# A change to a kernel

A Trainium2 kernel in raw Bass. Each change is traced through the code before it is run; then its result is given, and at the end why.

## The inputs

The reference program's inputs, by name, type and shape:

~~~text
L0_attn_x: float32 [16, 256, 128]
L0_attn_mask: int32 [4, 256]
L0_attn_Wq: float32 [128, 128]
L0_attn_bq: float32 [128]
L0_attn_Wk: float32 [128, 128]
L0_attn_bk: float32 [128]
L0_attn_Wv: float32 [128, 128]
L0_attn_bv: float32 [128]
L0_attn_Wo: float32 [128, 128]
L0_attn_bo: float32 [128]
L0_ffn_w_router: float32 [16, 128]
L0_ffn_gate_up_proj: float32 [16, 128, 512]
L0_ffn_down_proj: float32 [16, 256, 128]
L0_ffn_w_gate: float32 [256, 128]
L0_ffn_w_up: float32 [256, 128]
L0_ffn_w_down: float32 [128, 256]
~~~

## The kernel

This version passes the check below. Parts that the changes do not touch are left out, as marked.

~~~python
from contextlib import ExitStack
import concourse.bass as bass
from concourse import mybir
F32 = mybir.dt.float32
BF16 = mybir.dt.bfloat16
I32 = mybir.dt.int32
U32 = mybir.dt.uint32
ALU = mybir.AluOpType
ACT = mybir.ActivationFunctionType
AX = mybir.AxisListType.X
P = 128
EPS = 1e-5
EPS_DEN = 1e-6
RSQRT_MAGIC = float(0x5F3759DF)
def live(index, count):
    return not isinstance(index, int) or 0 <= index < count
def at_least(eng, sem, count):
    if not isinstance(count, int) or count > 0:
        eng.wait_ge(sem, count)
def run_steps(eng, body, first, lo, hi, last, unroll, ring):
    assert (hi - lo) % unroll == 0 and unroll % ring == 0
    for s in range(first, last):
        body(s, s % ring)
def run_quads(eng, body, first, lo, hi, last):
    assert (hi - lo) % 2 == 0
    for q in range(first, last):
        for k in range(4):
            body(q, k, q % 2)
def tiles(first, count=1):
    return bass.ds(first, count) if not isinstance(first, int) else slice(first, first + count)
def flat(ap):
    return ap.rearrange("p a b -> p (a b)")
class Series:
    def __init__(self, eng, sem, base):
        self.eng, self.sem, self.count = eng, sem, base
    def done(self, ins):
        ins.then_inc(self.sem, 1)
        self.count = self.count + 1
    def wait(self):
        at_least(self.eng, self.sem, self.count)
# ... lines 41 to 46 left out
    yield series.done(fused(out=ve, in0=sq_even, scalar=width * EPS, in1=sq_odd, op0=ALU.add, op1=ALU.add))
    series.wait()
    yield series.done(fused(out=t, in0=t, scalar=0.25, in1=t, op0=ALU.mult, op1=ALU.mult))
    yield series.done(tensor(mean2, mean_even, mean_odd, ALU.add))
    series.wait()
    yield series.done(fused(out=ve, in0=ve, scalar=1.0 / width, in1=t, op0=ALU.mult, op1=ALU.add))
# ... lines 53 to 59 left out
    yield series.done(fused(out=t, in0=t, scalar=-10.0 / 3.0, in1=t, op0=ALU.add, op1=ALU.mult))
    series.wait()
    yield series.done(fused(out=y, in0=t, scalar=5.0, in1=y, op0=ALU.add, op1=ALU.mult))
# ... lines 63 to 65 left out
    yield series.done(fused(out=t, in0=t, scalar=-27.0 / 1024.0, in1=ve, op0=ALU.mult, op1=ALU.mult))
    series.wait()
    yield series.done(fused(out=rs, in0=t, scalar=0.5625, in1=y, op0=ALU.add, op1=ALU.mult))
# ... lines 69 to 74 left out
        yield fused(out=nm, in0=mean2, scalar=-0.5, in1=rs, op0=ALU.mult, op1=ALU.mult)
RSTD_STEPS = 13
ALLOC_STEPS = 17
def finish(steps):
    for ins in steps:
        pass
    return ins
def build(nc, x, w_att, b_qkv, bo, w_ffn, gate_up, down, out):
    B, S, D = out.shape
    NH = 16
    HD = D // NH
    E = w_ffn.shape[1] % D
    F = gate_up.shape[1] // (2 * E)
    FC = F // P
    NTOK = B * S
    NT = NTOK // P
    TPB = S // P
    ST = (NTOK + E * (P - 1)) // P
    GT = 4
    NG = NT // GT
    QUADS = -(-ST // 4)
    GD = GT * D
    KVW = NH * HD * HD
    CW = D + NH
    assert D == P and TPB == 2 and NT % GT == 0
    RW = 2 * D + 4
    SCALE, SHIFT, TOKEN = 2 * D, 2 * D + 1, 2 * D + 2
    x_dram = x.rearrange("p (t d) -> p t d", d=D)
    out_rows = out.rearrange("b s d -> (b s) d")
    sorted_rows = nc.dram_tensor("sorted_rows", (ST * P, RW), F32, kind="Internal").ap()
    sorted_tiles = sorted_rows.rearrange("(j p) d -> p j d", p=P)
    cleared_rows = sorted_rows.rearrange("(p j) d -> p j d", p=P)
    with ExitStack() as ctx:
        def sb(name, shape, dt=F32):
            return ctx.enter_context(nc.sbuf_tensor(name, shape, dt))
        def sem(name):
            return ctx.enter_context(nc.semaphore(name))
        col_index = sb("col_index", [P, P])
        row_index = sb("row_index", [P, 1])
        row_start = sb("row_start", [P, 1])
        ident = sb("ident", [P, P])
        upto = sb("upto", [P, P])
        ones = sb("ones", [P, E])
        before_bf = sb("before_bf", [P, P], BF16)
        ones_bf = sb("ones_bf", [P, P], BF16)
        from_last = sb("from_last", [P, E])
        row_index_less = sb("row_index_less", [P, 1])
        head_start = sb("head_start", [P, CW])
        in_head = sb("in_head", [P, CW])
        head_mask = sb("head_mask", [P, CW])
        wait_taker = sb("wait_taker", [P, 1])
        w_qkvo = sb("w_qkvo", [P, 4 * D])
        w_qkv, w_o = w_qkvo[:, 0:3 * D], w_qkvo[:, 3 * D:4 * D]
        w_all = sb("w_ffn", [P, 2 * F + FC * D + E])
        w_g, w_u = w_all[:, 0:F], w_all[:, F:2 * F]
        w_d = w_all[:, 2 * F:2 * F + FC * D].rearrange("p (c d) -> p c d", d=D)
        w_r = w_all[:, 2 * F + FC * D:2 * F + FC * D + E]
        neg_mean = sb("neg_mean", [P, P])
        mean_row = sb("mean_row", [1, P])
        b_row = sb("b_row", [1, 3 * D])
        w_exp = sb("w_exp", [P, E, 2 * F])
        w_exp_down = sb("w_exp_down", [P, E, FC, D])
        bias = sb("bias", [P, D])
        bias_left = sb("bias_left", [P, D])
        bias_part = sb("bias_part", [P, 3, D], BF16)
        bias_rows = sb("bias_rows", [P, D], BF16)
        rows = sb("rows", [P, ST, RW])
        stats = sb("stats", [P, NT, 6])
        rs1 = sb("rs1", [P, NT])
# ... lines 144 to 170 left out
        hT = sb("hT", [P, FC, GD])
# ... lines 172 to 206 left out
        pair = [ctx.enter_context(nc.psum_tensor(f"banks{2 * i}", [P, 1024], F32)) for i in range(4)]
        bank = [pair[i // 2][:, 512 * (i % 2):512 * (i % 2 + 1)] for i in range(8)]
        CHUNKS = [(0, 4), (4, NT)]
        LOADS = [(0, 4), (4, 16), (16, NT)]
# ... lines 211 to 260 left out
        s_h = sem("shared_h")
        s_sh = sem("shared_down")
        s_sh_out = sem("shared_stored")
        s_logit = sem("logits_ready")
        s_top = sem("top_found")
        s_route = sem("routing_steps")
        s_chosen = sem("expert_chosen")
        s_rank = sem("ranks_counted")
        s_alloc = sem("allocation_steps")
        s_slot = sem("slots_ready")
        s_tanh = sem("half_tanh_ready")
        s_score = sem("score_ready")
        s_scale = sem("scales_ready")
        s_scattered = sem("rows_scattered")
        s_tile_rank = sem("tile_ranks_ready")
        s_tile_row = sem("tile_ranks_turned")
        s_experts = sem("tile_experts_ready")
        s_quad = [sem(f"quad_loaded{i}") for i in range(4)]
        s_loaded = sem("slot_quads_loaded")
        s_xs = sem("xs_ready")
        s_xs_t = sem("xs_transposed")
        s_xsT = sem("xsT_ready")
        s_wn = sem("expert_weights_copied")
        s_gue = sem("expert_gate_up")
        s_silue = sem("expert_silu")
        s_he = sem("expert_h_ready")
        s_de = sem("expert_down")
# ... lines 288 to 294 left out
        CH = 6
        Z_READ, S_READ = [2, 1], [3, 2]
        SN = RSTD_STEPS + 1
        EXTRA, MAINS_FROM = 2, 12
        SQ = RSTD_STEPS + 1
        NORM_STEPS = [4, 3, 2, 1]
        ADDED_BY_POOL = 4 * (QUADS - 2)
        ps_qkv = [bank[0], bank[1]]
        ps_s = [pair[1], pair[2]]
        ps_xT, ps_o = bank[6], bank[7]
        ps_t2, ps_r, ps_y2, ps_rank = bank[6], bank[0], bank[1], bank[7]
        ps_g, ps_u = [bank[2], bank[3]], [bank[4], bank[5]]
        ps_gue, ps_ye, ps_xs = [bank[2], bank[3]], [bank[0], bank[1]], bank[6]
        ps_turn = bank[5]
        block = ctx.enter_context(nc.Block())
        @block.sync
        def _(sp):
            sp.dma_start(w_qkvo[:], w_att).then_inc(s_w, 16)
            for c, (t0, t1) in enumerate(LOADS):
                sp.dma_start(rows[:, t0:t1, 0:D], x_dram[:, t0:t1, :]).then_inc(s_x[c], 16)
            sp.dma_start(w_all[:], w_ffn).then_inc(s_w2, 16)
            sp.wait_ge(s_zero, 1)
            for j in range(0, ST, ST - NT):
                n = min(ST - NT, ST - j)
                sp.dma_start(cleared_rows[:, j:j + n, :], rows[:, NT:NT + n, :]).then_inc(s_cleared, 16)
            for e in range(0, E, 4):
                sp.dma_start(w_exp[:, e:e + 4, :],
                             gate_up[:, e * 2 * F:(e + 4) * 2 * F].rearrange("h (e f) -> h e f", f=2 * F)
                             ).then_inc(s_wexp, 16)
                sp.dma_start(w_exp_down[:, e:e + 4, :, :],
                             down[:, e * FC * D:(e + 4) * FC * D].rearrange("f (e c h) -> f e c h", c=FC, h=D)
                             ).then_inc(s_wexp, 16)
            sp.wait_ge(s_scattered, 16 * NT)
            quads = [(q, min(q + 4, ST)) for q in range(0, ST, 4)]
            for n, (j0, j1) in enumerate(quads):
                if n >= 4:
                    sp.wait_ge(s_quad[n % 4], 16 * (n // 4))
                    sp.sem_inc(s_loaded, 1)
                sp.dma_start(rows[:, j0:j1, :], sorted_tiles[:, j0:j1, :]).then_inc(s_quad[n % 4], 16)
            for n in range(len(quads), len(quads) + 4):
                sp.wait_ge(s_quad[n % 4], 16 * (n // 4))
                sp.sem_inc(s_loaded, 1)
        @block.gpsimd
        def _(pool):
            whole = dict(allow_small_or_imprecise_dtypes=True)
            nc.gpsimd.iota(col_index[:], [[1, P]], 0, 0, **whole).then_inc(s_iota, 1)
            nc.gpsimd.iota(row_index[:], [[0, 1]], 0, 1, **whole).then_inc(s_iota, 1)
            nc.gpsimd.iota(row_index_less[:], [[0, 1]], 1 - HD, 1, **whole)
            nc.gpsimd.iota(head_start[:, 0:D].rearrange("p (h d) -> p h d", h=NH), [[HD, NH], [0, HD]], 0, 0, **whole)
            nc.gpsimd.iota(head_start[:, D:CW], [[HD, NH]], 0, 0, **whole).then_inc(s_iota, 1)
            nc.gpsimd.iota(row_start[:], [[0, 1]], 0, P, **whole).then_inc(s_iota, 1)
            nc.gpsimd.memset(bias_rows[:], 0.0).then_inc(s_bias_clear, 1)
            nc.gpsimd.memset(rows[:, NT:ST, :], 0.0).then_inc(s_zero, 1)
            nc.gpsimd.iota(rows[:, 0:NT, TOKEN], [[-P, NT]], NTOK, -1, **whole)
            nc.gpsimd.memset(rows[:, 0:NT, TOKEN + 1], 0.0)
            def step1(t, u):
                pool.wait_ge(s_elu, 2 * (t + 1))
                at_least(pool, s_att, t - 3)
                nc.gpsimd.tensor_tensor(qk[:, u, :], ex[:, u % 2, :], rl[:, u % 2, :], ALU.add).then_inc(s_qk, 1)
                pool.wait_ge(s_qk, t + 1)
                pool.wait_ge(s_v, t + 1)
                at_least(pool, s_s, t - 2)
                k = qk[:, u, D:2 * D].rearrange("p (h o d) -> p h o d", h=NH, o=1).to_broadcast([P, NH, HD, HD])
                v = vv[:, u % 2, 0:D].rearrange("p (h m o) -> p h m o", h=NH, o=1).to_broadcast([P, NH, HD, HD])
                nc.gpsimd.tensor_tensor(kv[:, u, :].rearrange("p (h m d) -> p h m d", h=NH, m=HD),
                                        k, v, ALU.mult).then_inc(s_kv, 1)
            run_steps(pool, step1, 0, 4, 28, NT, 8, 4)
            for g in range(NG):
                u = g % 2
                own = slice(GT * g, GT * (g + 1))
                pool.wait_ge(s_tanh, g + 1)
                nc.gpsimd.tensor_scalar(score[:, u, :], half_tanh[:], 0.5, 0.5,
                                        ALU.mult, ALU.add).then_inc(s_score, 1)
                pool.wait_ge(s_score, g + 1)
                pos = slice(GT * (g + 1), GT * (g + 2))
                nc.gpsimd.tensor_tensor(rows[:, own, SCALE], rstd2[:, 0, pos], score[:, u, :],
                                        ALU.mult).then_inc(s_scale, 1)
                nc.gpsimd.tensor_tensor(rows[:, own, SHIFT], nmean2[:, 0, pos], score[:, u, :],
                                        ALU.mult).then_inc(s_scale, 1)
                pool.wait_ge(s_scale, 2 * g + 2)
                pool.wait_ge(s_sh_out, g + 1)
                pool.wait_ge(s_slot, g + 1)
                if g == 0:
                    pool.wait_ge(s_cleared, 16 * len(range(0, ST, ST - NT)))
                for t in range(GT * g, GT * (g + 1)):
                    nc.gpsimd.indirect_dma_start(
                        out=sorted_rows, out_offset=bass.IndirectOffsetOnAxis(ap=slot_i[:, t:t + 1], axis=0),
                        in_=rows[:, t, :], in_offset=None).then_inc(s_scattered, 16)
            for j in range(ST + 1):
                if j < ADDED_BY_POOL:
                    r = flat(rows[:, j:j + 1, 0:D])
                    pool.wait_ge(s_yn, j + 1)
                    nc.gpsimd.tensor_tensor(r, r, yn[:, j % 4, :], ALU.add).then_inc(s_fin, 1)
                if j > 0:
                    if j <= ADDED_BY_POOL:
                        pool.wait_ge(s_fin, j)
                    else:
                        pool.wait_ge(s_fin_last, j - ADDED_BY_POOL)
                    nc.gpsimd.indirect_dma_start(
                        out=out_rows, out_offset=bass.IndirectOffsetOnAxis(ap=token_i[:, j - 1:j], axis=0),
                        in_=rows[:, j - 1, 0:D], in_offset=None,
                        bounds_check=NTOK - 1, oob_is_err=False).then_inc(s_out, 16)
            pool.wait_ge(s_out, 16 * ST)
        @block.scalar
        def _(act):
            act.dma_start(b_row[:], b_qkv).then_inc(s_b, 16)
            act.dma_start(bias[:], bo.rearrange("(o d) -> o d", o=1).to_broadcast([P, D])).then_inc(s_bias, 16)
            def bias_row(n):
                if n:
                    act.wait_ge(s_bias_left, n)
                nc.scalar.copy(bias_part[:, n, :], (bias_left if n else bias)[:]).then_inc(s_bias_part, 1)
                act.wait_ge(s_bias_part, n + 1)
                row = slice(32 * n, 32 * n + 1)
                nc.scalar.copy(bias_rows[row, :], bias_part[row, n, :]).then_inc(s_bias_rows, 1)
            act.wait_ge(s_bias, 16)
            act.wait_ge(s_bias_clear, 1)
            bias_row(0)
            def step1(t, u):
                if live(t + 4, NT):
                    at = t + 4
                    act.wait_ge(s_norm1, len(CHUNKS) if not isinstance(t, int) else
                                1 + max(c for c, (t0, _) in enumerate(CHUNKS) if t0 <= at))
                    at_least(act, s_xn_t, t + 3)
                    nc.scalar.activation(xn[:, u % 2, :], flat(rows[:, tiles(at), 0:D]), ACT.Identity,
                                         bias=nm1[:, tiles(at)], scale=rs1[:, tiles(at)]).then_inc(s_xn, 1)
                if live(t + 3, NT):
                    act.wait_ge(s_xn_t, t + 4)
                    at_least(act, s_qkv, t + 2)
                    if u % 2 and live(t, NT):
                        act.wait_ge(s_q_t, t + 1)
                    nc.scalar.copy(xnT[:, (u + 3) % 2, :], ps_xT[:, 0:D]).then_inc(s_xnT, 1)
                if t in (-2, 0):
                    bias_row(1 if t else 2)
                if u % 2 and live(t, NT):
                    act.wait_ge(s_q_t, t + 1)
                    at_least(act, s_carried, t - 1)
                    nc.scalar.copy(qT[:], ps_xT[:, D:2 * D]).then_inc(s_qT, 2)
                if live(t - 2, NT):
                    act.wait_ge(s_att_t, t - 1)
                    at_least(act, s_y, t - 2)
                    nc.scalar.copy(attT[:], ps_o[:, 0:D]).then_inc(s_attT, 1)
                if live(t + 2, NT):
                    act.wait_ge(s_qkv, t + 3)
                    at_least(act, s_qk, t + 1)
                    nc.scalar.activation(neg[:, u % 2, :], ps_qkv[u % 2][:, 0:2 * D], ACT.Relu, scale=-1.0).then_inc(s_neg, 1)
                    nc.scalar.activation(rl[:, u % 2, :], ps_qkv[u % 2][:, 0:2 * D], ACT.Relu).then_inc(s_elu, 1)
                    act.wait_ge(s_neg, t + 3)
                    nc.scalar.activation(ex[:, u % 2, :], neg[:, u % 2, :], ACT.Exp, scale=-1.0).then_inc(s_elu, 1)
                    at_least(act, s_kv, t + 1)
                    nc.scalar.copy(vv[:, u % 2, 0:D], ps_qkv[u % 2][:, 2 * D:3 * D]).then_inc(s_v, 1)
                if live(t - 2, NT):
                    act.wait_ge(s_y, t - 1)
                    nc.scalar.copy(flat(rows[:, tiles(t - 2), D:2 * D]), ps_o[:, D:2 * D]).then_inc(s_y_out, 1)
            def step2(s, u):
                if live(s, NG):
                    for f in range(FC):
                        act.wait_ge(s_gu, 2 * s + 1 + f)
                        at_least(act, s_h, 2 * s - 1 + f)
                        nc.scalar.activation(silu_g[:, f, :], ps_g[f][:], ACT.Silu).then_inc(s_silu, 1)
                if live(s + 1, NG):
                    act.wait_ge(s_xm_t, s + 2)
                    at_least(act, s_logit, s)
                    nc.scalar.copy(xmT[:, (u + 1) % 2, :], ps_t2[:]).then_inc(s_xmT, 1)
                if live(s + 3, NG):
                    act.wait_ge(s_norm2, s + 4)
                    for k in range(GT):
                        c = tiles(GT * (s + 3) + k)
                        ins = nc.scalar.activation(
                            ya[:, (u + 1) % 2, k * D:(k + 1) * D], flat(rows[:, c, D:2 * D]),
                            ACT.Identity, bias=nmean2[:, 1, c], scale=rstd2[:, 1, c])
                        if k % 2:
                            ins.then_inc(s_ya, 1)
                if live(s + 2, NG):
                    act.wait_ge(s_norm2, s + 4)
                    at_least(act, s_xm_t, s + 1)
                    for k in range(GT):
                        c = tiles(GT * (s + 3) + k)
                        ins = nc.scalar.activation(
                            xm[:, u % 2, k * D:(k + 1) * D], flat(rows[:, tiles(GT * (s + 2) + k), 0:D]),
                            ACT.Identity, bias=nmean2[:, 0, c], scale=rstd2[:, 0, c])
                    ins.then_inc(s_xm, 1)
                if live(s, NG):
                    act.wait_ge(s_top, s + 1)
                    at_least(act, s_score, s)
                    nc.scalar.activation(half_tanh[:], top[:, u, :], ACT.Tanh, scale=0.5).then_inc(s_tanh, 1)
                    act.wait_ge(s_sh, s + 1)
                    nc.scalar.copy(rows[:, tiles(GT * s, GT), D:2 * D],
                                   ps_y2[:].rearrange("p (t d) -> p t d", d=D)).then_inc(s_sh_out, 1)
            run_steps(act, step1, -4, 4, 28, NT - 2, 8, 4)
            step2(-3, 1)
            step1(NT - 2, 2)
            step1(NT - 1, 3)
            step2(-2, 0)
            step1(NT, 0)
            step1(NT + 1, 1)
            run_steps(act, step2, -1, 1, 5, NG, 2, 2)
            act.wait_ge(s_experts, 1)
            act.wait_ge(s_wexp, 16 * (E // 4) * 2)
            def step3(q, u, parity):
                j = 4 * q + u
                if live(j + 4, ST):
                    e = act.value_load(tile_expert[0:1, tiles(j + 4)], min_val=0, max_val=E - 1)
                    if u == 0:
                        act.wait_ge(s_loaded, q + 2)
                    at_least(act, s_xs_t, j + 3)
                    r = rows[:, tiles(j + 4), :]
                    nc.scalar.activation(xs[:, u % 2, :], flat(r[:, :, 0:D]), ACT.Identity,
                                         bias=flat(r[:, :, SHIFT:SHIFT + 1]),
                                         scale=flat(r[:, :, SCALE:SCALE + 1])).then_inc(s_xs, 1)
                if live(j + 3, ST):
                    act.wait_ge(s_xs_t, j + 4)
                    at_least(act, s_gue, j + 2)
                    nc.scalar.copy(xsT[:, (u + 1) % 2, :], ps_xs[:, 0:D]).then_inc(s_xsT, 1)
                if live(j + 2, ST):
                    act.wait_ge(s_gue, j + 3)
                    at_least(act, s_he, j + 1)
                    nc.scalar.activation(silu_e[:, u % 2, :], ps_gue[u % 2][:, 0:F], ACT.Silu).then_inc(s_silue, 1)
                if live(j + 4, ST):
                    nc.scalar.copy(w_now[:, u % 2, :], flat(w_exp[:, bass.ds(e, 1), :])).then_inc(s_wn, 1)
            run_quads(act, step3, -1, 1, 9, 12)
        @block.vector
        def _(dve):
            setup = Series(dve, s_setup, 0)
            dve.wait_ge(s_iota, 2)
            nc.vector.tensor_scalar(ident[:], col_index[:], row_index[:], None, ALU.is_equal).then_inc(s_const, 1)
            nc.vector.memset(mean_row[:], 1.0 / D)
            nc.vector.memset(neg_mean[:], -1.0 / D).then_inc(s_mean, 1)
            def stats_of(t0, t1):
                for t in range(t0, t1):
                    yield nc.vector.bn_stats(stats[:, t, :], rows[:, t, 0:D])
            def norm_chunk(c, series):
                r = slice(*CHUNKS[c])
                return rstd_steps(nc, series, [stats[:, r, n] for n in range(6)], D,
                                  [scratch1[:, n, r] for n in range(4)], rs1[:, r], nm1[:, r], raised=True)
# ... lines 529 to 549 left out
            def left_of_bias(n):
                dve.wait_ge(s_bias_part, n + 1)
                if n:
                    dve.wait_ge(s_bias_left, n)
                nc.vector.tensor_tensor(bias_left[:], (bias_left if n else bias)[:], bias_part[:, n, :],
                                        ALU.subtract).then_inc(s_bias_left, 1)
# ... lines 556 to 570 left out
            def step1(t, u, others=iter(()), between=3):
                def other(count=between):
                    for _ in range(count):
                        next(others, None)
                multiplied = S_READ[u % 2]
                if live(t, NT):
                    dve.wait_ge(s_z, t + 1)
                    nc.vector.tensor_tensor(zq[:], ps_qkv[u % 2][:, 3 * D:4 * D], qk[:, u, 0:D],
                                            ALU.mult).then_inc(s_chain, 1)
                    other()
                if u % 2 == 0 and live(t, NT):
                    nc.vector.tensor_tensor(carry[:], ps_qkv[0][:, 0:CW], head_mask[:], ALU.mult).then_inc(s_chain, 1)
                    other()
                if live(t - 1, NT):
                    dve.wait_ge(s_chain, CH * (t - 1) + S_READ[1 - u % 2] + 3)
                    nc.vector.reciprocal(rden[:], rden[:]).then_inc(s_recip, 1)
                    other()
                if live(t, NT):
                    dve.wait_ge(s_s, t + 1)
                    nc.vector.tensor_tensor(
                        prod[:].rearrange("p (h m d) -> p h m d", h=NH, m=HD),
                        ps_s[u % 2][:].rearrange("p (h m d) -> p h m d", h=NH, m=HD),
                        qk[:, u, 0:D].rearrange("p (h o d) -> p h o d", h=NH, o=1).to_broadcast([P, NH, HD, HD]),
                        ALU.mult).then_inc(s_chain, 1)
                    other()
                if live(t - 1, NT):
                    dve.wait_ge(s_recip, t)
                    dve.wait_ge(s_chain, CH * t)
                    at_least(dve, s_att_t, t - 2)
                    nc.vector.tensor_tensor(att[:, 1 - u % 2, :].rearrange("p (h m) -> p h m", h=NH),
                                            num[:].rearrange("p (h m) -> p h m", h=NH),
                                            rden[:].rearrange("p (h o) -> p h o", o=1).to_broadcast([P, NH, HD]),
                                            ALU.mult).then_inc(s_att, 1)
                    other()
                if live(t, NT):
                    dve.wait_ge(s_chain, CH * t + Z_READ[u % 2])
                    nc.vector.tensor_reduce(den[:], zq[:].rearrange("p (h d) -> p h d", h=NH), AX,
                                            ALU.add).then_inc(s_chain, 1)
                    other()
                    dve.wait_ge(s_chain, CH * t + multiplied)
                    at_least(dve, s_att, t)
                    nc.vector.tensor_reduce(num[:], prod[:].rearrange("p (n d) -> p n d", d=HD), AX,
                                            ALU.add).then_inc(s_chain, 1)
                    other()
                    dve.wait_ge(s_chain, CH * t + multiplied + 1)
                    if u % 2 == 0:
                        nc.vector.tensor_scalar(rden[:], den[:], EPS_DEN, None, ALU.add).then_inc(s_chain, 1)
                        other()
                    else:
                        dve.wait_ge(s_carried, t + 1)
                        nc.vector.scalar_tensor_tensor(out=rden[:], in0=den[:], scalar=EPS_DEN,
                                                       in1=ps_xT[:, 3 * D:2 * D + CW],
                                                       op0=ALU.add, op1=ALU.add).then_inc(s_chain, 1)
                        other()
                        dve.wait_ge(s_chain, CH * t + multiplied + 2)
                        nc.vector.tensor_tensor(num[:], num[:], ps_xT[:, 2 * D:3 * D], ALU.add).then_inc(s_chain, 1)
                        other()
                other(99)
            def slot_steps(g, u):
# ... lines 630 to 633 left out
                def wide(ap):
                    return ap.rearrange("p (o e) -> p o e", o=1).to_broadcast([P, GT, E])
# ... lines 636 to 650 left out
                sr.wait()
                ends = flat(all_ends[:, tiles(g + 1), :])
                yield sr.done(scalar(ends, given[:], flat(all_ends[:, tiles(g), E - 1:E]), None, ALU.add))
                sr.wait()
                yield sr.done(tensor(shift_new[:], ends, room[:, now, :], ALU.subtract))
# ... lines 656 to 664 left out
                sr.wait()
                yield sr.done(tensor(slot_of[:], slot_of[:], chosen[:, now, :, :], ALU.mult))
                sr.wait()
                yield sr.done(nc.vector.tensor_reduce(slot[:], slot_of[:], AX, ALU.add))
                sr.wait()
                yield nc.vector.tensor_copy(slot_i[:, tiles(GT * g, GT)], slot[:]).then_inc(s_slot, 1)
            def h_and_choice_steps(s, u):
                logits = ps_r[:, 0:GT * E].rearrange("p (k e) -> p k e", e=E)
                def h(f):
                    dve.wait_ge(s_silu, 2 * s + 1 + f)
                    at_least(dve, s_sh, s)
                    return nc.vector.tensor_tensor(hT[:, f, :], silu_g[:, f, :], ps_u[f][:], ALU.mult).then_inc(s_h, 1)
                final = isinstance(s, int) and s == NG - 1
                if not final:
                    yield h(0)
                dve.wait_ge(s_logit, s + 1)
                yield nc.vector.tensor_reduce(top[:, u, :], logits, AX, ALU.max).then_inc(s_top, 1)
                if not final:
                    yield h(1)
                dve.wait_ge(s_top, s + 1)
                yield nc.vector.tensor_tensor(
                    is_top[:], logits, top[:, u, :].rearrange("p (k o) -> p k o", o=1).to_broadcast([P, GT, E]),
                    ALU.is_equal).then_inc(s_route, 1)
                dve.wait_ge(s_route, 3 * s + 1)
                yield nc.vector.tensor_tensor(
                    is_top[:], is_top[:], from_last[:].rearrange("p (o e) -> p o e", o=1).to_broadcast([P, GT, E]),
                    ALU.mult).then_inc(s_route, 1)
                dve.wait_ge(s_route, 3 * s + 2)
                yield nc.vector.tensor_reduce(first_top[:], is_top[:], AX, ALU.max).then_inc(s_route, 1)
                dve.wait_ge(s_route, 3 * s + 3)
                yield nc.vector.tensor_tensor(
                    chosen[:, u, :, :], is_top[:],
                    first_top[:].rearrange("p (k o) -> p k o", o=1).to_broadcast([P, GT, E]),
                    ALU.is_equal).then_inc(s_chosen, 1)
                if final:
                    yield h(0)
                    yield h(1)
            def prepare_steps(s, u):
                norm = Series(dve, s_series2, SN * (s + 3))
                if isinstance(s, int) and s <= 0:
                    dve.wait_ge(s_y_out, NT if s == 0 else GT * (s + 4))
                if live(s + 3, NG):
                    for k in range(GT):
                        ins = nc.vector.bn_stats(stats2[:, 1, k, :], flat(rows[:, tiles(GT * (s + 3) + k), D:2 * D]))
                        if k < GT - 1 or live(s + 2, NG):
                            yield ins
                if live(s + 2, NG):
                    for half in range(2):
                        dve.wait_ge(s_ya, 2 * (s + 2) + 1 + half)
                        xg = rows[:, tiles(GT * (s + 2) + 2 * half, 2), 0:D]
                        yield nc.vector.tensor_tensor(
                            xg, xg, ya[:, u % 2, 2 * half * D:2 * (half + 1) * D].rearrange("p (t d) -> p t d", d=D),
                            ALU.add).then_inc(s_x1, 1)
                    dve.wait_ge(s_x1, 2 * (s + 3))
                    nc.vector.memset(wait_taker[:], 0.0)
                    for k in range(GT):
                        ins = nc.vector.bn_stats(stats2[:, 0, k, :], flat(rows[:, tiles(GT * (s + 2) + k), 0:D]))
                        if k < GT - 1:
                            yield ins
                kinds = slice(0 if live(s + 2, NG) else 1, 2 if live(s + 3, NG) else 1)
                if kinds.start < kinds.stop:
                    norm.done(ins)
                    yield ins
                    c = tiles(GT * (s + 3), GT)
                    steps = rstd_steps(nc, norm, [stats2[:, kinds, :, n] for n in range(6)], D,
                                       [scratch2[:, n, kinds, :] for n in range(4)],
                                       rstd2[:, kinds, c], nmean2[:, kinds, c])
                    for n, ins in enumerate(steps):
                        if n == RSTD_STEPS:
                            ins.then_inc(s_norm2, 1)
                        yield ins
            def step2(s, u):
                slots = slot_steps(s - 1, 1 - u) if live(s - 1, NG) else iter(())
                mains = h_and_choice_steps(s, u) if live(s, NG) else iter(())
                for n, ins in enumerate(prepare_steps(s, u)):
                    for _ in range(EXTRA if n == GT - 1 else 1):
                        next(slots, None)
                    if n >= MAINS_FROM and (n - MAINS_FROM) % 2 == 0:
                        next(mains, None)
                for ins in slots:
                    pass
                for ins in mains:
                    pass
            run_steps(dve, step1, 0, 4, 28, 28, 8, 4)
            step1(NT - 4, 0, prepare_steps(-3, 1))
            step1(NT - 3, 1)
            step1(NT - 2, 2, prepare_steps(-2, 0))
            step1(NT - 1, 3)
            step1(NT, 0)
            run_steps(dve, step2, -1, 1, 5, NG + 1, 2, 2)
            dve.wait_ge(s_slot, NG)
            dve.wait_ge(s_iota, 4)
            setup.done(nc.vector.tensor_scalar(flat(passed[:]), flat(all_ends[:, 1:, :]), row_start[:], None, ALU.is_le))
            setup.wait()
            nc.vector.tensor_reduce(tile_rank[:], flat(passed[:]), AX, ALU.add).then_inc(s_tile_rank, 1)
            dve.wait_ge(s_tile_row, 1)
            setup.done(nc.vector.tensor_copy(tile_expert[:], ps_turn[0:1, 0:P]))
            setup.wait()
            nc.vector.tensor_scalar(tile_expert[:], tile_expert[:], E - 1, None, ALU.bitwise_and).then_inc(s_experts, 1)
            norms3 = {}
            def step3(q, u, parity):
                j = 4 * q + u
                def norm_step(count=1):
                    for _ in range(count):
                        next(norms3["steps"], None)
                if u == 0 and live(q - 1, QUADS):
                    n = min(4, ST - 4 * (q - 1)) if isinstance(q, int) else 4
                    norm = Series(dve, s_series3, SQ * (q - 1))
                    norms3["n"] = n
                    norms3["steps"] = norm_quad(q, n, norm, 1 - parity)
                elif u == 0:
                    norms3["steps"] = iter(())
                if live(j - 8, ST):
                    i = tiles(j - 8)
                    if u == 0:
                        dve.wait_ge(s_series3, SQ * (q - 1))
                    if live(j - 12, ST):
                        dve.wait_ge(s_fin, min(j - 11, ADDED_BY_POOL) if isinstance(j, int) else j - 11)
                    nc.vector.tensor_scalar(yn[:, u, :], flat(rows[:, i, D:2 * D]), rstd3[:, parity, u:u + 1],
                                            nmean3[:, parity, u:u + 1], ALU.mult, ALU.add).then_inc(s_yn, 1)
                if u:
                    norm_step()
                at_least(dve, s_sum, min(j, ST) if isinstance(j, int) else j)
                if live(j + 2, ST):
                    dve.wait_ge(s_silue, j + 3)
                    at_least(dve, s_de, j + 1)
                    nc.vector.tensor_tensor(hT_e[:, u % 2, :], silu_e[:, u % 2, :], ps_gue[u % 2][:, F:2 * F],
                                            ALU.mult).then_inc(s_he, 1)
                if u:
                    norm_step()
                if live(j - 1, ST):
                    nc.vector.bn_stats(stats3[:, (u + 3) % 4, :],
                                       flat(rows[:, tiles(j - 1), D:2 * D])).then_inc(s_stats3, 1)
                norm_step()
                if live(j - 8, ST) and isinstance(j, int) and j - 8 >= ADDED_BY_POOL:
                    dve.wait_ge(s_yn, j - 7)
                    nc.vector.tensor_tensor(flat(rows[:, i, 0:D]), flat(rows[:, i, 0:D]), yn[:, u, :],
                                            ALU.add).then_inc(s_fin_last, 1)
                if live(j, ST):
                    r = flat(rows[:, tiles(j), D:2 * D])
                    dve.wait_ge(s_de, j + 1)
                    nc.vector.tensor_tensor(r, ps_ye[u % 2][:, 0:D], r, ALU.add).then_inc(s_sum, 1)
                norm_step(NORM_STEPS[u])
                if u == 3:
                    norm_step(20)
            def norm_quad(q, n, norm, parity):
                dve.wait_ge(s_stats3, min(4 * q, ST) if isinstance(q, int) else 4 * q)
                for ins in rstd_steps(nc, norm, [stats3[:, 0:n, k] for k in range(6)], D,
                                      [scratch3[:, k, 0:n] for k in range(4)], rstd3[:, parity, 0:n],
                                      nmean3[:, parity, 0:n]):
                    last = ins
                    yield ins
                norm.done(last)
                c = tiles(4 * (q - 1), n)
                yield nc.vector.tensor_scalar(token_i[:, c], rows[:, c, TOKEN], -1.0, float(NTOK),
                                              ALU.mult, ALU.add)
            run_quads(dve, step3, -1, 3, 11, QUADS + 2)
        @block.tensor
        def _(pe):
            def step1(t, u):
                odd = u % 2
                if live(t, NT):
                    pe.wait_ge(s_qk, t + 1)
                    pe.wait_ge(s_v, t + 1)
                    if isinstance(t, int) and t == 0:
                        pe.wait_ge(s_const, 4)
                    ins = nc.tensor.matmul(ps_qkv[u % 2][:, 3 * D:4 * D], upto[:], qk[:, u, D:2 * D],
                                           start=True, stop=True)
                    if not odd:
                        ins = nc.tensor.matmul(ps_qkv[0][:, 0:CW], qk[:, u, D:2 * D], vv[:, 0, :],
                                               start=True, stop=True)
                    ins.then_inc(s_z, 1)
                    pe.wait_ge(s_kv, t + 1)
                    at_least(pe, s_chain, CH * (t - 2) + S_READ[odd])
                    for half in range(2):
                        cols = slice(half * 512, (half + 1) * 512)
                        ins = nc.tensor.matmul(ps_s[u % 2][:, cols], upto[:], kv[:, u, cols], start=True, stop=True)
                    ins.then_inc(s_s, 1)
                if not odd and live(t - 1, NT):
                    pe.wait_ge(s_chain, CH * t)
                if live(t + 3, NT):
                    pe.wait_ge(s_xn, t + 4)
                    at_least(pe, s_xnT, t + 3)
                    nc.tensor.transpose(ps_xT[:, 0:D], xn[:, (u + 3) % 2, :], ident[:]).then_inc(s_xn_t, 1)
                if odd and live(t, NT):
                    nc.tensor.transpose(ps_xT[:, D:2 * D], qk[:, u, 0:D], ident[:]).then_inc(s_q_t, 2)
                if live(t - 2, NT):
                    pe.wait_ge(s_att, t - 1)
                    at_least(pe, s_y_out, t - 2)
                    nc.tensor.transpose(ps_o[:, 0:D], att[:, u % 2, :], ident[:]).then_inc(s_att_t, 1)
                if live(t + 2, NT):
                    pe.wait_ge(s_xnT, t + 3)
                    if isinstance(t, int) and t == -2:
                        pe.wait_ge(s_folded, 1)
                    at_least(pe, s_chain, CH * t + Z_READ[odd])
                    nc.tensor.matmul(ps_qkv[u % 2][:, 0:3 * D], xnT[:, u % 2, :], w_qkv,
                                     start=True, stop=True).then_inc(s_qkv, 1)
                if live(t - 2, NT):
                    pe.wait_ge(s_attT, t - 1)
                    if t == 2:
                        pe.wait_ge(s_const, 2)
                        pe.wait_ge(s_bias_rows, 3)
                    nc.tensor.matmul(ps_o[:, D:2 * D], ones_bf[:], bias_rows[:],
                                     start=True, stop=False)
                    nc.tensor.matmul(ps_o[:, D:2 * D], attT[:], w_o, start=False, stop=True).then_inc(s_y, 1)
                if odd and live(t, NT):
                    pe.wait_ge(s_qT, t + 1)
                    pe.wait_ge(s_chain, CH * (t - 1) + Z_READ[0])
                    nc.tensor.matmul(ps_xT[:, 2 * D:2 * D + CW], qT[:], carry[:], start=True, stop=True
                                     ).then_inc(s_carried, 2)
# ... lines 875 to 877 left out
            pe.wait_ge(s_w, 16)
            nc.tensor.matmul(ps_s[0][:, 0:3 * D], neg_mean[:], w_qkv, start=False, stop=True).then_inc(s_fold, 1)
            pe.wait_ge(s_const, 1)
            run_steps(pe, step1, -3, 4, 28, NT + 2, 8, 4)
            def step2(s, u):
                def gate_up_of(f):
                    if live(s, NG):
                        at_least(pe, s_h, 2 * s - 1 + f)
                        nc.tensor.matmul(ps_g[f][:], w_g[:, f * P:(f + 1) * P], xmT[:, u % 2, :],
                                         start=True, stop=True)
                        nc.tensor.matmul(ps_u[f][:], w_u[:, f * P:(f + 1) * P], xmT[:, u % 2, :],
                                         start=True, stop=True).then_inc(s_gu, 1)
                if live(s, NG):
                    pe.wait_ge(s_xmT, s + 1)
                gate_up_of(0)
                if live(s, NG):
                    at_least(pe, s_chosen, s)
                    for k in range(GT):
                        ins = nc.tensor.matmul(ps_r[:, k * E:(k + 1) * E], xmT[:, u % 2, k * P:(k + 1) * P],
                                               w_r, start=True, stop=True)
                    ins.then_inc(s_logit, 1)
                gate_up_of(1)
                if live(s + 1, NG):
                    pe.wait_ge(s_xm, s + 2)
                    at_least(pe, s_xmT, s + 1)
                    for k in range(GT):
                        ins = nc.tensor.transpose(ps_t2[:, k * P:(k + 1) * P],
                                                  xm[:, (u + 1) % 2, k * D:(k + 1) * D], ident[:])
                    ins.then_inc(s_xm_t, 1)
                def rank():
                    n = GT * E
                    pick = chosen[:, u, :, :].rearrange("p k e -> p (k e)")
                    pe.wait_ge(s_chosen, s + 1)
                    nc.tensor.matmul(ps_rank[:, 0:n], before_bf[:], pick, start=True, stop=False)
                    for k in range(1, GT):
                        nc.tensor.matmul(ps_rank[:, k * E:n], ones_bf[:], pick[:, 0:n - k * E],
                                         start=False, stop=k == GT - 1)
                    for k in range(GT):
                        ins = nc.tensor.matmul(ps_rank[:, n:n + E], ones_bf[:], pick[:, k * E:(k + 1) * E],
                                               start=k == 0, stop=k == GT - 1)
                    ins.then_inc(s_rank, 1)
                if isinstance(s, int) and s == NG - 1:
                    rank()
                if live(s, NG):
                    pe.wait_ge(s_h, 2 * s + 2)
                    at_least(pe, s_sh_out, s)
                    for k in range(GT):
                        for f in range(FC):
                            ins = nc.tensor.matmul(ps_y2[:, k * D:(k + 1) * D], hT[:, f, k * P:(k + 1) * P],
                                                   w_d[:, f, :], start=f == 0, stop=f == FC - 1)
                    ins.then_inc(s_sh, 1)
                if live(s, NG) and not (isinstance(s, int) and s == NG - 1):
                    rank()
            pe.wait_ge(s_w2, 16)
            pe.wait_ge(s_const, 7)
            pe.wait_ge(s_xnT, NT)
            pe.wait_ge(s_chain, CH * NT)
            step2(-1, 1)
            pe.wait_ge(s_chain, CH * NT)
            pe.wait_ge(s_y_out, NT)
            run_steps(pe, step2, 0, 1, 7, NG, 2, 2)
            pe.wait_ge(s_tile_rank, 1)
            nc.tensor.matmul(ps_turn[0:1, 0:P], tile_rank[:], ident[:], start=True, stop=True).then_inc(s_tile_row, 1)
            def step3(q, u, parity):
                j = 4 * q + u
                if live(j, ST):
                    e = pe.value_load(tile_expert[0:1, tiles(j)], min_val=0, max_val=E - 1)
                if live(j + 3, ST):
                    pe.wait_ge(s_xs, j + 4)
                    at_least(pe, s_xsT, j + 3)
                    nc.tensor.transpose(ps_xs[:, 0:D], xs[:, (u + 1) % 2, :], ident[:]).then_inc(s_xs_t, 1)
                if live(j + 2, ST):
                    pe.wait_ge(s_xsT, j + 3)
                    pe.wait_ge(s_wn, j + 3)
                    at_least(pe, s_he, j + 1)
                    for c in range(2 * FC):
                        ins = nc.tensor.matmul(ps_gue[u % 2][:, c * P:(c + 1) * P],
                                               w_now[:, u % 2, c * P:(c + 1) * P], xsT[:, u % 2, :],
                                               start=True, stop=True)
                    ins.then_inc(s_gue, 1)
                if live(j, ST):
                    pe.wait_ge(s_he, j + 1)
                    at_least(pe, s_sum, j - 1)
                    for c in range(FC):
                        ins = nc.tensor.matmul(ps_ye[u % 2][:, 0:D], hT_e[:, u % 2, c * P:(c + 1) * P],
                                               flat(w_exp_down[:, bass.ds(e, 1), c, :]),
                                               start=c == 0, stop=c == FC - 1)
                    ins.then_inc(s_de, 1)
            pe.wait_ge(s_experts, 1)
            pe.wait_ge(s_wexp, 16 * (E // 4) * 2)
            run_quads(pe, step3, -1, 1, 9, QUADS)
_INS = ["x", "w_att", "b_qkv", "bo", "w_ffn", "gate_up", "down"]
def kernel(**inputs):
# ... lines 971 to 975 left out
    D = x_shape[-1]
    def by_row(w):
        return np.swapaxes(w.reshape(-1, P, w.shape[-1]), 0, 1).reshape(P, -1)
# ... lines 979 to 991 left out
    for name in _INS:
        a = np.ascontiguousarray(laid[name])
        arrays[f"in_{name}"] = a
        args.append(nc.dram_tensor(f"in_{name}", a.shape, mybir.dt.from_np(a.dtype), kind="ExternalInput").ap())
    out = nc.dram_tensor("out_0", x_shape, F32, kind="ExternalOutput").ap()
# ... lines 997 to 1000 left out
~~~

## The check

Each version is built for the chip and then run in the instruction-level simulator with its race detector on. The run must end, and the outputs must be finite and agree with the reference within bounds. A version can fail by a data race, a semaphore race, a deadlock, NaN or inf, wrong values, a read of memory that it has not written, or a refusal by the build. The simulator fills memory that was never written with NaN and refuses most reads of bytes that still belong to an earlier tile.

## Change 1, to the kernel above

~~~diff
--- before.py
+++ after.py
@@ -128,6 +128,7 @@
         w_all = sb("w_ffn", [P, 2 * F + FC * D + E])
         w_g, w_u = w_all[:, 0:F], w_all[:, F:2 * F]
         w_d = w_all[:, 2 * F:2 * F + FC * D].rearrange("p (c d) -> p c d", d=D)
+        w_g_u = w_all[:, 0:2 * F]
         w_r = w_all[:, 2 * F + FC * D:2 * F + FC * D + E]
         neg_mean = sb("neg_mean", [P, P])
         mean_row = sb("mean_row", [1, P])
@@ -305,7 +306,7 @@
         ps_t2, ps_r, ps_y2, ps_rank = bank[6], bank[0], bank[1], bank[7]
         ps_g, ps_u = [bank[2], bank[3]], [bank[4], bank[5]]
         ps_gue, ps_ye, ps_xs = [bank[2], bank[3]], [bank[0], bank[1]], bank[6]
-        ps_turn = bank[5]
+        ps_turn, ps_idle = bank[5], bank[4]
         block = ctx.enter_context(nc.Block())
         @block.sync
         def _(sp):
@@ -325,13 +326,13 @@
                              down[:, e * FC * D:(e + 4) * FC * D].rearrange("f (e c h) -> f e c h", c=FC, h=D)
                              ).then_inc(s_wexp, 16)
             sp.wait_ge(s_scattered, 16 * NT)
-            quads = [(q, min(q + 4, ST)) for q in range(0, ST, 4)]
-            for n, (j0, j1) in enumerate(quads):
+            pieces = [(0, 1), (1, 4)] + [(q, min(q + 4, ST)) for q in range(4, ST, 4)]
+            for n, (j0, j1) in enumerate(pieces):
                 if n >= 4:
                     sp.wait_ge(s_quad[n % 4], 16 * (n // 4))
                     sp.sem_inc(s_loaded, 1)
                 sp.dma_start(rows[:, j0:j1, :], sorted_tiles[:, j0:j1, :]).then_inc(s_quad[n % 4], 16)
-            for n in range(len(quads), len(quads) + 4):
+            for n in range(len(pieces), len(pieces) + 4):
                 sp.wait_ge(s_quad[n % 4], 16 * (n // 4))
                 sp.sem_inc(s_loaded, 1)
         @block.gpsimd
@@ -377,6 +378,8 @@
                 if g == 0:
                     pool.wait_ge(s_cleared, 16 * len(range(0, ST, ST - NT)))
                 for t in range(GT * g, GT * (g + 1)):
+                    if g == NG - 1:
+                        pool.wait_ge(s_sh_out, g + 1 + t - GT * g)
                     nc.gpsimd.indirect_dma_start(
                         out=sorted_rows, out_offset=bass.IndirectOffsetOnAxis(ap=slot_i[:, t:t + 1], axis=0),
                         in_=rows[:, t, :], in_offset=None).then_inc(s_scattered, 16)
@@ -478,8 +481,14 @@
                     at_least(act, s_score, s)
                     nc.scalar.activation(half_tanh[:], top[:, u, :], ACT.Tanh, scale=0.5).then_inc(s_tanh, 1)
                     act.wait_ge(s_sh, s + 1)
-                    nc.scalar.copy(rows[:, tiles(GT * s, GT), D:2 * D],
-                                   ps_y2[:].rearrange("p (t d) -> p t d", d=D)).then_inc(s_sh_out, 1)
+                    if s < NG - 1:
+                        nc.scalar.copy(rows[:, tiles(GT * s, GT), D:2 * D],
+                                       ps_y2[:].rearrange("p (t d) -> p t d", d=D)).then_inc(s_sh_out, 1)
+                    else:
+                        for k in range(GT):
+                            act.wait_ge(s_sh, s + 1 + k)
+                            nc.scalar.copy(flat(rows[:, tiles(GT * s + k), D:2 * D]), ps_y2[:, k * D:(k + 1) * D]
+                                           ).then_inc(s_sh_out, 1)
             run_steps(act, step1, -4, 4, 28, NT - 2, 8, 4)
             step2(-3, 1)
             step1(NT - 2, 2)
@@ -487,7 +496,8 @@
             step2(-2, 0)
             step1(NT, 0)
             step1(NT + 1, 1)
-            run_steps(act, step2, -1, 1, 5, NG, 2, 2)
+            for g in range(-1, NG):
+                step2(g, g % 2)
             act.wait_ge(s_experts, 1)
             act.wait_ge(s_wexp, 16 * (E // 4) * 2)
             def step3(q, u, parity):
@@ -495,7 +505,9 @@
                 if live(j + 4, ST):
                     e = act.value_load(tile_expert[0:1, tiles(j + 4)], min_val=0, max_val=E - 1)
                     if u == 0:
-                        act.wait_ge(s_loaded, q + 2)
+                        act.wait_ge(s_loaded, q + 3 if q >= 0 else 1)
+                    elif j == -3:
+                        act.wait_ge(s_loaded, 2)
                     at_least(act, s_xs_t, j + 3)
                     r = rows[:, tiles(j + 4), :]
                     nc.scalar.activation(xs[:, u % 2, :], flat(r[:, :, 0:D]), ACT.Identity,
@@ -674,12 +686,11 @@
                     dve.wait_ge(s_silu, 2 * s + 1 + f)
                     at_least(dve, s_sh, s)
                     return nc.vector.tensor_tensor(hT[:, f, :], silu_g[:, f, :], ps_u[f][:], ALU.mult).then_inc(s_h, 1)
-                final = isinstance(s, int) and s == NG - 1
-                if not final:
-                    yield h(0)
+                routed_first = s >= NG - 2
+                yield h(0)
                 dve.wait_ge(s_logit, s + 1)
                 yield nc.vector.tensor_reduce(top[:, u, :], logits, AX, ALU.max).then_inc(s_top, 1)
-                if not final:
+                if not routed_first:
                     yield h(1)
                 dve.wait_ge(s_top, s + 1)
                 yield nc.vector.tensor_tensor(
@@ -696,8 +707,7 @@
                     chosen[:, u, :, :], is_top[:],
                     first_top[:].rearrange("p (k o) -> p k o", o=1).to_broadcast([P, GT, E]),
                     ALU.is_equal).then_inc(s_chosen, 1)
-                if final:
-                    yield h(0)
+                if routed_first:
                     yield h(1)
             def prepare_steps(s, u):
                 norm = Series(dve, s_series2, SN * (s + 3))
@@ -751,7 +761,8 @@
             step1(NT - 2, 2, prepare_steps(-2, 0))
             step1(NT - 1, 3)
             step1(NT, 0)
-            run_steps(dve, step2, -1, 1, 5, NG + 1, 2, 2)
+            for g in range(-1, NG + 1):
+                step2(g, g % 2)
             dve.wait_ge(s_slot, NG)
             dve.wait_ge(s_iota, 4)
             setup.done(nc.vector.tensor_scalar(flat(passed[:]), flat(all_ends[:, 1:, :]), row_start[:], None, ALU.is_le))
@@ -916,7 +927,7 @@
                         ins = nc.tensor.matmul(ps_rank[:, n:n + E], ones_bf[:], pick[:, k * E:(k + 1) * E],
                                                start=k == 0, stop=k == GT - 1)
                     ins.then_inc(s_rank, 1)
-                if isinstance(s, int) and s == NG - 1:
+                if s >= NG - 2:
                     rank()
                 if live(s, NG):
                     pe.wait_ge(s_h, 2 * s + 2)
@@ -925,8 +936,9 @@
                         for f in range(FC):
                             ins = nc.tensor.matmul(ps_y2[:, k * D:(k + 1) * D], hT[:, f, k * P:(k + 1) * P],
                                                    w_d[:, f, :], start=f == 0, stop=f == FC - 1)
-                    ins.then_inc(s_sh, 1)
-                if live(s, NG) and not (isinstance(s, int) and s == NG - 1):
+                        if k == GT - 1 or s == NG - 1:
+                            ins.then_inc(s_sh, 1)
+                if live(s, NG) and s < NG - 2:
                     rank()
             pe.wait_ge(s_w2, 16)
             pe.wait_ge(s_const, 7)
@@ -935,9 +947,14 @@
             step2(-1, 1)
             pe.wait_ge(s_chain, CH * NT)
             pe.wait_ge(s_y_out, NT)
-            run_steps(pe, step2, 0, 1, 7, NG, 2, 2)
+            for g in range(NG):
+                step2(g, g % 2)
             pe.wait_ge(s_tile_rank, 1)
             nc.tensor.matmul(ps_turn[0:1, 0:P], tile_rank[:], ident[:], start=True, stop=True).then_inc(s_tile_row, 1)
+            for n, products in ((NT - 5, 1), (NT - 4, 1), (NT - 3, 1), (NT - 2, 1), (NT - 1, 1), (NT, 2)):
+                pe.wait_ge(s_scattered, 16 * n)
+                for _ in range(products):
+                    nc.tensor.matmul(ps_idle[:], ident[:], w_g_u[:, 0:4 * P], start=True, stop=True)
             def step3(q, u, parity):
                 j = 4 * q + u
                 if live(j, ST):
~~~

### Trace

1. The diff, hunk by hunk.
 - `w_g_u` names columns 0:2F of `w_all`.
 - `ps_idle = bank[4]`, which is also `ps_u[0]`.
 - SP: `pieces` splits rows 0:4 into (0,1) and (1,4); touches `s_quad`, `s_loaded`.
 - Pool: for g = NG-1 each scatter also waits `s_sh_out` at g+1+t-GT*g.
 - ACT step2: the last group copies `ps_y2` (bank 1) in four column pieces, waiting `s_sh` at s+1+k and adding 4 to `s_sh_out`.
 - ACT, DVE and PE: `run_steps` for step2 becomes plain loops.
 - ACT step3: new `s_loaded` thresholds.
 - DVE: `h(0)` always comes first; `h(1)` follows the choice for s >= NG-2.
 - PE: `rank()` precedes the down products for s >= NG-2; `s_sh` rises per k for s = NG-1.
 - PE: seven idle products into bank 4, after waits on `s_scattered` at 16*(NT-5) … 16*NT.

2. Loops. `run_steps` already ran `for s in range(first, last): body(s, s % ring)`. With ring 2, `range(-1, NG)` and `g % 2` give (-1,1), (0,0), (1,1), and so on. The calls are identical; DVE's end NG+1 and PE's start 0 agree too. Every s is an int, so `s >= NG - 2` is a plain comparison.

3. Pieces. There are QUADS+1 pieces. `s_loaded` reaches n after the first n pieces: SP waits on `s_quad[n % 4]` at 16*(n//4), one DMA in flight per semaphore. ACT at q=-1, u=0 reads row 0 after `s_loaded` 1; j=-3 reads row 1 after 2, which covers rows 1:4. At q=0, `q + 3` = 3 covers rows 4:8. At q=QUADS-2 it is QUADS+1, the last piece; the tail loop runs four trips and increments for the last four pieces. Bytes and count match.

4. Reordered choice. Does it deadlock at s=NG-2? PE issues gate/up 0, the logits (`s_chosen` >= NG-2, from the previous group), gate/up 1 (`s_h` >= 2s, previous group), the transposes (`s_xm` >= NG, which ACT raises in step2(NG-3)), then rank on `s_chosen` >= NG-1. DVE issues h(0) after the first silu, then the choice, then h(1). Neither the choice nor the silus need rank(NG-2), so no cycle forms. At s=NG-1 the chain is the same without transposes.

5. Could rank(NG-2) overwrite bank 7 while slots(NG-3) still read it? For s=NG-2, `live(s + 2, NG)` and `live(s + 3, NG)` are false, so `prepare_steps` yields nothing; `for ins in slots` drains every slot step before `mains` begins. `s_chosen` therefore rises from a DVE instruction issued after them. Parts of slot_steps are left out, but its last printed steps run behind `sr.wait()` chains. Nothing fails on the printed lines.

6. `hT` and `silu_g`. h(f) waits `s_sh` >= s; up to NG-1 each earlier group gave one increment, so the wait still means the previous down products finished. ACT's silu waits `s_h` >= 2s-1+f, and h(0) still counts before h(1). Both orders hold.

7. Down products at s=NG-1. PE waits on `s_sh_out` once: `at_least(pe, s_sh_out, s)`. Then it runs k=0 (two products into `ps_y2[:, 0:128]`) and, under `if k == GT - 1 or s == NG - 1: ins.then_inc(s_sh, 1)`, raises `s_sh` to NG. It goes straight on to k=1 into columns 128:256, then k=2 and k=3. No wait stands between the k's.

8. ACT waits `s_sh` >= NG+k and reads `ps_y2[:, k * D:(k + 1) * D]`. At k=0 the threshold is NG, met as soon as k=0's products finish, while k=1's products are next on PE. Earlier ACT work in that step does not delay it past them: `half_tanh` needs `s_top` >= NG, and rank, which PE runs before the down products, already waited for `s_chosen` >= NG.

9. Do disjoint columns make this safe? Bytes: k=0 reads columns 0:128 and k=1 writes 128:256, so no byte overlaps. Bank: `ps_y2` is bank[1], 512 fp32 columns in one 2 KiB bank, and both accesses cover all 128 partitions. The Trainium skill's PSUM page states that a TensorE write and a ScalarE read of one bank × quadrant at once raise a collision, disjoint columns included, and that reads then return wrong data. So the unit that must be ordered is the bank.

10. Is there an unseen edge from ACT's read back to PE's next write? The only PE wait on `s_sh_out` is the one before k=0. ACT's copy k=0 and PE's products k=1..3 are unordered. Copies k=1 and k=2 meet the same exposure; k=3 alone is clear. The old code raised `s_sh` once after all four k, which closed this. The surrounding code orders whole banks: in step1, ACT waits `s_q_t` before copying `ps_xT[:, 0:D]` although the transpose that wait covers writes columns D:2D of the same bank.

11. Pool. `s_sh_out` before the last group is NG-1; the four copies raise it to NG+3. Scatter t waits NG..NG+3, which matches, so each scatter reads a row block whose own copy has finished.

12. Idle products. `ident` is a [P, P] SBUF operand and `w_g_u[:, 0:4 * P]` needs 2F >= 512; the two h per group give FC=2, F=256, so 512 columns fit. `w_all` was loaded (`s_w2`). Bank 4 was last read by h(0) of NG-1, ordered through `s_h`. Operands are legal.

13. The waits there read `s_scattered` at 16*(NT-5) while later scatters are in flight on the same semaphore, with no Pool wait between scatters. The Trainium skill's DMA page says increments of DMAs sharing a semaphore can fill an intermediate count, so different increments can meet these waits. This is a second suspicion, a semaphore race. No data depends on those waits, since the idle products read only `ident` and the weights.

14. Ranking. The bank 1 conflict occurs in the last shared down product. That is before PE reaches the turn product and the idle waits, which need DVE's tile ranks. It is open on every run because PE never waits between k's. The semaphore race on `s_scattered` comes later in the program. The forecast is that the race detector reports ACT reading bank 1 against PE writing it.

Verdict before the run: it fails with a data race (chance of passing: 6 in 100).

### Result

The version failed with a data race.

~~~text
PsumBankConflict: PSUM bank conflict (core 0): Activation READ(banks0) and the earlier PE WRITE(banks0) both use PSUM bank 1, partitions 0-31, and nothing orders them: the earlier instruction is PE instruction #530 and engine Activation is only synchronized with PE instructions through #524.
Prior Instruction I-6036 :  PE Matmult out=[dt.float32@banks0_set+896:[[1024, 128], [1, 128]]] in=[dt.float32@w_ffn_set+640:[[784, 128], [1, 128]], dt.float32@hT_set+896:[[1024, 128], [1, 128]]] start_tensor_calc=False stop_tensor_calc=True tile_size=(128, 128) tile_position=(0, 0)  update:S[shared_down]++1
Current Instruction I-1643 : ACT TensorCopy wait:S[shared_down]>=8 out=[dt.float32@rows_set+7408:[[12220, 128], [1, 128]]] in=[dt.float32@banks0_set+512:[[1024, 128], [1, 128]]]  update:S[shared_stored]++1
~~~

## Trying a fix

Steps 7 to 10 found this: Activation's TensorCopy with wait shared_down>=8 reads banks0+512, piece k=0 of bank 1; PE #530 writes +896, piece k=3, while PE is ordered only through #524. Separate banks per piece keep the piecewise copies; step 13's shared s_scattered count is mended too.

~~~diff
--- before.py
+++ after.py
@@ -274,4 +274,5 @@
         s_scale = sem("scales_ready")
         s_scattered = sem("rows_scattered")
+        s_late = [sem(f"late_row_scattered{i}") for i in range(5)]
         s_tile_rank = sem("tile_ranks_ready")
         s_tile_row = sem("tile_ranks_turned")
@@ -308,4 +309,5 @@
         ps_gue, ps_ye, ps_xs = [bank[2], bank[3]], [bank[0], bank[1]], bank[6]
         ps_turn, ps_idle = bank[5], bank[4]
+        ps_last = [bank[1], bank[2], bank[3], bank[6]]
         block = ctx.enter_context(nc.Block())
         @block.sync
@@ -326,5 +328,7 @@
                              down[:, e * FC * D:(e + 4) * FC * D].rearrange("f (e c h) -> f e c h", c=FC, h=D)
                              ).then_inc(s_wexp, 16)
-            sp.wait_ge(s_scattered, 16 * NT)
+            sp.wait_ge(s_scattered, 16 * (NT - 5))
+            for late in s_late:
+                sp.wait_ge(late, 16)
             pieces = [(0, 1), (1, 4)] + [(q, min(q + 4, ST)) for q in range(4, ST, 4)]
             for n, (j0, j1) in enumerate(pieces):
@@ -383,5 +387,5 @@
                     nc.gpsimd.indirect_dma_start(
                         out=sorted_rows, out_offset=bass.IndirectOffsetOnAxis(ap=slot_i[:, t:t + 1], axis=0),
-                        in_=rows[:, t, :], in_offset=None).then_inc(s_scattered, 16)
+                        in_=rows[:, t, :], in_offset=None).then_inc(s_scattered if t < NT - 5 else s_late[t - NT + 5], 16)
             for j in range(ST + 1):
                 if j < ADDED_BY_POOL:
@@ -488,5 +492,5 @@
                         for k in range(GT):
                             act.wait_ge(s_sh, s + 1 + k)
-                            nc.scalar.copy(flat(rows[:, tiles(GT * s + k), D:2 * D]), ps_y2[:, k * D:(k + 1) * D]
+                            nc.scalar.copy(flat(rows[:, tiles(GT * s + k), D:2 * D]), ps_last[k][:, k * D:(k + 1) * D]
                                            ).then_inc(s_sh_out, 1)
             run_steps(act, step1, -4, 4, 28, NT - 2, 8, 4)
@@ -934,6 +938,7 @@
                     at_least(pe, s_sh_out, s)
                     for k in range(GT):
+                        ps_down = ps_last[k] if s == NG - 1 else ps_y2
                         for f in range(FC):
-                            ins = nc.tensor.matmul(ps_y2[:, k * D:(k + 1) * D], hT[:, f, k * P:(k + 1) * P],
+                            ins = nc.tensor.matmul(ps_down[:, k * D:(k + 1) * D], hT[:, f, k * P:(k + 1) * P],
                                                    w_d[:, f, :], start=f == 0, stop=f == FC - 1)
                         if k == GT - 1 or s == NG - 1:
@@ -952,6 +957,7 @@
             pe.wait_ge(s_tile_rank, 1)
             nc.tensor.matmul(ps_turn[0:1, 0:P], tile_rank[:], ident[:], start=True, stop=True).then_inc(s_tile_row, 1)
-            for n, products in ((NT - 5, 1), (NT - 4, 1), (NT - 3, 1), (NT - 2, 1), (NT - 1, 1), (NT, 2)):
-                pe.wait_ge(s_scattered, 16 * n)
+            for landed, count, products in [(s_scattered, 16 * (NT - 5), 1)] + [
+                    (s_late[i], 16, 2 if i == 4 else 1) for i in range(5)]:
+                pe.wait_ge(landed, count)
                 for _ in range(products):
                     nc.tensor.matmul(ps_idle[:], ident[:], w_g_u[:, 0:4 * P], start=True, stop=True)
~~~

Banks 2 and 3 are free once s_h reaches 2 * s + 2, bank 6 once s_xmT reaches NG, and their next writes follow the last copies through the scatters and s_loaded. Banks 4 and 5 stay with the idle and turn products. Each late scatter owns a semaphore, so every scatter wait counts all increments on it. The risks are five more semaphores, whose total is not printed, and left-out lines that might use s_scattered; both look small. Chance of passing: 86 in 100.

The patched version passed the check.

The run confirms that the patched version passes the check; it was not run on a chip. The piece banks cure the reported fault and keep all four piecewise copies, at the price of banks 2, 3 and 6 for the last group. The `s_late` hunks use five more semaphores, and no run tested them alone.

## Why change 1 failed

The deciding rule stands in the message and in the Trainium skill's PSUM page: different engines must be ordered per bank and quadrant, not per address. Before the change, one `s_sh` increment after all four k kept the ACT copy behind every write of the group. A chip would be harmed whenever the accesses overlap in time: that page measures `PSUM_COLLISION` and wrong reads even at disjoint columns.

The trace in hindsight. Steps 7 to 10 decided it: the early `s_sh` increment, the missing PE wait between the k's, and the bank as the unit of order.

Step 13 is false in "with no Pool wait between scatters": the change itself puts `pool.wait_ge(s_sh_out, g + 1 + t - GT * g)` before each scatter of the last group. What is missing is a wait on `s_scattered`. The doubt drawn there survives that: a later scatter's increment is ordered neither after PE's wait nor after the increments that the wait counts. The failing run stopped earlier, so no run showed this race. The patched version does not have it: `s_scattered` counts only the first NT - 5 scatters, and each of the last five has its own semaphore in `s_late`.

Step 5 rested partly on left-out lines of slot_steps.

To carry over. When one completion signal for a PSUM tile is split into several so that ACT or DVE can drain it early, check whether PE still writes the same bank in the same 32-partition quadrant after the first signal; disjoint columns do not separate them.
